# A change to a kernel

A Trainium2 kernel in Tile for eight cores. Each change is traced through the code before it is run; then its result is given, and at the end why.

## The inputs

From the reference program:

~~~python
kernel_name = 'mk_decoder_preln_d1_seqx_r4_eece21'
~~~

The reference program's inputs, by name, type and shape, before any split over the cores:

~~~text
x: bfloat16 [32, 128, 256]
ctx_1024: bfloat16 [32, 128, 256]
L0_attn_Wq: bfloat16 [256, 256]
L0_attn_bq: bfloat16 [256]
L0_attn_Wk: bfloat16 [256, 256]
L0_attn_bk: bfloat16 [256]
L0_attn_Wv: bfloat16 [256, 256]
L0_attn_bv: bfloat16 [256]
L0_attn_Wo: bfloat16 [256, 256]
L0_attn_bo: bfloat16 [256]
L0_xattn_Wq: bfloat16 [256, 256]
L0_xattn_bq: bfloat16 [256]
L0_xattn_Wk: bfloat16 [256, 256]
L0_xattn_bk: bfloat16 [256]
L0_xattn_Wv: bfloat16 [256, 256]
L0_xattn_bv: bfloat16 [256]
L0_xattn_Wo: bfloat16 [256, 256]
L0_xattn_bo: bfloat16 [256]
L0_ffn_router_w: bfloat16 [8, 256]
L0_ffn_expert_weights: bfloat16 [8, 256, 256]
~~~

## The kernel

This version passes the check below.

~~~python
from concourse import bass, mybir
FP = mybir.dt.float32
BF = mybir.dt.bfloat16
ACT = mybir.ActivationFunctionType
ALU = mybir.AluOpType
AX = mybir.AxisListType
EPS = 1e-5
STAGGER = 3
def input_shard_spec():
    ax = ("core_a", "core_b", "hbm")
    return {"x": (ax, None, None), "ctx_1024": (ax, None, None)}
def kernel(tc, ins, outs):
    nc = tc.nc
    out = outs[0]
    B, T, H, NH, E = 4, 128, 256, 16, 8
    import contextlib
    es = contextlib.ExitStack()
    with es:
        cp = es.enter_context(tc.sbuf_pool(name="const", bufs=1))
        wp = es.enter_context(tc.sbuf_pool(name="work", bufs=3))
        psc = es.enter_context(tc.psum_pool(name="psc", bufs=2))
        pmm = es.enter_context(tc.psum_pool(name="pmm", bufs=4))
        def sc_tile(name):
            return psc.tile([128, 1024], FP, name=name, tag="sc")
        def mm_tile(shape, dt, name):
            return pmm.tile(shape, dt, name=name, tag="mm")
        nc.scalar.preload_act_table_set("natural_log_exp_and_others")
        xs = cp.tile([128, B, H], BF, name="xs")
        cs = cp.tile([128, B, H], BF, name="cs")
        xv = ins["x"].rearrange("b p f -> p b f")
        W = {}
        def load_w(name, key, eng):
            w = cp.tile([128, 2, H], BF, name="w_" + name)
            eng.dma_start(out=w[:], in_=ins[key].rearrange("(j p) f -> p j f", p=128))
            W[name] = w
        brow = cp.tile([4, H], BF, name="brow")
        nc.sync.dma_start(out=xs[:, 0:2, :], in_=xv[:, 0:2, :])
        load_w("aq", "L0_attn_Wq", nc.sync)
        nc.sync.dma_start(out=xs[:, 2:4, :], in_=xv[:, 2:4, :])
        load_w("ak", "L0_attn_Wk", nc.sync)
        for i, k in enumerate(["L0_attn_bq", "L0_attn_bk", "L0_attn_bv", "L0_xattn_bv"]):
            (nc.scalar if i < 2 else nc.sync).dma_start(out=brow[i : i + 1, :], in_=ins[k][:].unsqueeze(0))
        nc.sync.dma_start(out=cs[:], in_=ins["ctx_1024"].rearrange("b p f -> p b f"))
        load_w("av", "L0_attn_Wv", nc.sync)
        load_w("xk", "L0_xattn_Wk", nc.sync)
        load_w("xv", "L0_xattn_Wv", nc.sync)
        load_w("ao", "L0_attn_Wo", nc.sync)
        load_w("xq", "L0_xattn_Wq", nc.sync)
        load_w("xo", "L0_xattn_Wo", nc.sync)
        borow = cp.tile([128, 4, H], BF, name="borow")
        nc.gpsimd.memset(borow[:], 0.0)
        for i, k in enumerate(["L0_attn_bo", "L0_xattn_bo", "L0_xattn_bq"]):
            nc.sync.dma_start(out=borow[0:1, i, :], in_=ins[k][:].unsqueeze(0))
        rrow = cp.tile([8, H], BF, name="rrow")
        nc.sync.dma_start(out=rrow[:], in_=ins["L0_ffn_router_w"][:, :])
        we = cp.tile([128, E, 2, H], BF, name="we")
        for q in range(2):
            nc.sync.dma_start(
                out=we[:, 4 * q : 4 * q + 4],
                in_=ins["L0_ffn_expert_weights"][4 * q : 4 * q + 4].rearrange("e (j p) f -> p e j f", p=128),
            )
        idf = cp.tile([128, 128], FP, name="idf")
        ident = cp.tile([128, 128], BF, name="ident")
        nc.gpsimd.memset(idf[:], 1.0)
        nc.gpsimd.affine_select(out=idf[:], in_=idf[:], pattern=[[-1, 128]], compare_op=ALU.is_equal, fill=0.0, base=0, channel_multiplier=1)
        nc.vector.tensor_copy(ident[:], idf[:])
        warm = cp.tile([128, 512], BF, name="warm")
        nc.vector.memset(warm[:], 0.0)
        for i in range(9):
            wps = mm_tile([128, 512], FP, "wps")
            nc.tensor.matmul(wps[:], lhsT=warm[:, 0:128], rhs=warm[:], start=True, stop=True)
        S = cp.tile([128, 16, 16], BF, name="S")
        nc.gpsimd.memset(S[:], 1.0)
        nc.gpsimd.affine_select(out=S[:], in_=S[:], pattern=[[-8, 16], [0, 16]], compare_op=ALU.is_ge, fill=0.0, base=0, channel_multiplier=1)
        nc.gpsimd.affine_select(out=S[:], in_=S[:], pattern=[[8, 16], [0, 16]], compare_op=ALU.is_ge, fill=0.0, base=7, channel_multiplier=-1)
        ml = cp.tile([128, 8], FP, name="ml")
        nc.vector.tensor_reduce(out=ml[:], in_=idf[:].rearrange("p (c l) -> p l c", l=8), axis=AX.X, op=ALU.add)
        mb = cp.tile([128, 128], BF, name="mb")
        nc.gpsimd.memset(mb[:], 0.0)
        nc.gpsimd.affine_select(out=mb[:], in_=mb[:], pattern=[[-1, 128]], compare_op=ALU.is_ge, fill=-30000.0, base=64, channel_multiplier=1)
        nc.gpsimd.affine_select(out=mb[:], in_=mb[:], pattern=[[1, 128]], compare_op=ALU.is_ge, fill=-30000.0, base=64, channel_multiplier=-1)
        e4 = cp.tile([128, 4], FP, name="e4")
        nc.gpsimd.memset(e4[:], 1.0)
        nc.gpsimd.affine_select(out=e4[:], in_=e4[:], pattern=[[-32, 4]], compare_op=ALU.is_ge, fill=0.0, base=0, channel_multiplier=1)
        nc.gpsimd.affine_select(out=e4[:], in_=e4[:], pattern=[[32, 4]], compare_op=ALU.is_ge, fill=0.0, base=15, channel_multiplier=-1)
        meo = cp.tile([128, 2], FP, name="meo")
        nc.vector.tensor_reduce(out=meo[:, 0:1], in_=e4[:], axis=AX.X, op=ALU.add)
        nc.vector.tensor_scalar(out=meo[:, 1:2], in0=meo[:, 0:1], scalar1=-1.0, scalar2=1.0, op0=ALU.mult, op1=ALU.add)
        ones1 = cp.tile([128, 128], BF, name="ones1")
        nc.gpsimd.memset(ones1[:], 0.0)
        nc.gpsimd.memset(ones1[0:1, :], 1.0)
        epsc = cp.tile([128, 1], FP, name="epsc")
        nc.gpsimd.memset(epsc[:], EPS)
        vaug = cp.tile([128, B, NH, 17], BF, name="vaug")
        nc.gpsimd.memset(vaug[:], 1.0)
        bcol = cp.tile([128, 2, 4], FP, name="bcol")
        for j in range(2):
            bp = mm_tile([128, 4], BF, "bp")
            nc.tensor.transpose(bp[:], brow[:4, j * 128 : j * 128 + 128], ident[:4, :4])
            nc.vector.tensor_copy(bcol[:, j, :], bp[:])
        rT = cp.tile([128, 2, E], BF, name="rT")
        bvb = cp.tile([128, 2], BF, name="bvb")
        def late_consts():
            for j in range(2):
                rp = mm_tile([128, E], BF, "rp")
                nc.tensor.transpose(rp[:], rrow[:, j * 128 : j * 128 + 128], ident[:8, :8])
                nc.vector.tensor_copy(rT[:, j, :], rp[:])
            nc.vector.tensor_copy(bvb[:], bcol[:, :, 3])
            ps = mm_tile([1, H], FP, "bops")
            for k in range(2):
                nc.tensor.matmul(ps[:], lhsT=bvb[:, k : k + 1], rhs=W["xo"][:, k, :], start=(k == 0), stop=(k == 1))
            nc.vector.tensor_tensor(out=borow[0:1, 3, :], in0=ps[:], in1=borow[0:1, 1, :], op=ALU.add)
        def layernorm(src, dst, n, name):
            st = wp.tile([128, n, 6], FP, name=name + "st")
            mv = wp.tile([128, n, 2], FP, name=name + "mv")
            rs = wp.tile([128, n], FP, name=name + "rs")
            for i in range(n):
                nc.vector.bn_stats(out=st[:, i, :], in_=src[i])
                nc.vector.bn_aggr(out=mv[:, i, :], in_=st[:, i, :])
            nc.scalar.activation(out=rs[:], in_=mv[:, :, 1], func=ACT.Ln, bias=epsc[:], scale=1.0)
            nc.scalar.activation(out=rs[:], in_=rs[:], func=ACT.Exp, scale=-0.5)
            for i in range(n):
                nc.vector.tensor_scalar(out=dst[i], in0=src[i], scalar1=mv[:, i, 0:1], scalar2=rs[:, i : i + 1], op0=ALU.subtract, op1=ALU.mult)
        def transpose_tok(src, dst, eng):
            tp = mm_tile([128, 2, 128], BF, "tp")
            for j in range(2):
                nc.tensor.transpose(tp[:, j, :], src[:, j * 128 : j * 128 + 128], ident[:])
            if eng == "act":
                nc.scalar.copy(out=dst, in_=tp[:])
            else:
                nc.vector.tensor_copy(dst, tp[:])
        def projT(w, rhs, j, n, name):
            ps = mm_tile([128, n], FP, name)
            for k in range(2):
                r = rhs(k)
                o_ = ps[:] if len(r.shape) == 2 else ps[:].rearrange("p (a b) -> p a b", b=r.shape[2])
                nc.tensor.matmul(o_, lhsT=w[:, k, j * 128 : j * 128 + 128], rhs=r, start=(k == 0), stop=(k == 1))
            return ps
        cT = cp.tile([128, 2, B * T], BF, name="cT")
        xkT = cp.tile([128, 2, 2, B * T], BF, name="xkT")
        def ctx_part():
            for b in range(B):
                transpose_tok(cs[:, b, :], cT[:, :, b * T : b * T + T], "dve")
            for j in range(2):
                ps = projT(W["xk"], lambda k: cT[:, k, :], j, 512, "xkps")
                nc.vector.tensor_scalar(out=xkT[:, j, 0, :], in0=ps[:], scalar1=meo[:, 0:1], scalar2=None, op0=ALU.mult)
                nc.scalar.activation(out=xkT[:, j, 1, :], in_=ps[:], func=ACT.Copy, scale=meo[:, 1:2])
            for b in range(B):
                ps = mm_tile([128, H], FP, "xvps")
                for k in range(2):
                    nc.tensor.matmul(ps[:], lhsT=cT[:, k, b * T : b * T + T], rhs=W["xv"][:, k, :], start=(k == 0), stop=(k == 1))
                nc.scalar.copy(out=vaug[:, b, :, 0:16], in_=ps[:].rearrange("p (h d) -> p h d", d=16))
        xn = cp.tile([128, B, H], BF, name="xn")
        rda = cp.tile([128, 2 * B, NH], BF, name="rda")
        onec = cp.tile([128, 1], BF, name="onec")
        nc.gpsimd.memset(onec[:], 1.0)
        xnT = cp.tile([128, 2, B * T], BF, name="xnT")
        qkT = [cp.tile([128, 4, 256], BF, name=f"qkT{h}") for h in range(2)]
        qk16 = [cp.tile([16, 4, 8, 256], BF, name=f"qk16_{h}") for h in range(2)]
        vT = cp.tile([128, 2, B * T], BF, name="vT")
        def front(h):
            bs = [2 * h, 2 * h + 1]
            layernorm([xs[:, b, :] for b in bs], [xn[:, b, :] for b in bs], 2, "ln1")
            for b in bs:
                transpose_tok(xn[:, b, :], xnT[:, :, b * T : b * T + T], "dve")
            rhs = lambda k: xnT[:, k, h * 256 : h * 256 + 256].rearrange("p (e l) -> p l e", l=8)
            for i, (w, bi) in enumerate((("aq", 0), ("ak", 1))):
                for j in range(2):
                    ps = projT(W[w], rhs, j, 256, "qkps")
                    if j == 0:
                        nc.scalar.activation(out=qkT[h][:, 2 * i + j, :], in_=ps[:], func=ACT.Identity, bias=bcol[:, j, bi : bi + 1])
                    else:
                        nc.vector.tensor_scalar(out=qkT[h][:, 2 * i + j, :], in0=ps[:], scalar1=bcol[:, j, bi : bi + 1], scalar2=None, op0=ALU.add)
            for c in range(8):
                eng = nc.sync if c % 2 == 0 else nc.gpsimd
                eng.dma_start(out=qk16[h][:, :, c, :], in_=qkT[h][16 * c : 16 * c + 16, :, :])
        def attn_v():
            for j in range(2):
                ps = projT(W["av"], lambda k: xnT[:, k, :], j, 512, "avps")
                nc.scalar.activation(out=vT[:, j, :], in_=ps[:], func=ACT.Identity, bias=bcol[:, j, 2:3])
        x1 = [cp.tile([128, H], FP, name=f"x1_{b}") for b in range(B)]
        x2 = [cp.tile([128, H], FP, name=f"x2_{b}") for b in range(B)]
        def attn(b):
            h, o = b // 2, (b % 2) * 16
            et = wp.tile([128, NH, T], BF, name="et")
            for half in range(2):
                sc = sc_tile("sc")
                for i in range(8):
                    e = half * 8 + i
                    q = qk16[h][:, 0:2].rearrange("p j c (l e) -> p (j c l) e", e=32)[:, :, o + e]
                    k = qk16[h][:, 2:4].rearrange("p j c (l e) -> p (j c l) e", e=32)[:, :, o + e]
                    nc.tensor.matmul(sc[:, i * 128 : i * 128 + 128], lhsT=k, rhs=q, start=True, stop=True)
                nc.scalar.activation(out=et[:, half * 8 : half * 8 + 8, :], in_=sc[:].rearrange("p (e a) -> p e a", a=128), func=ACT.Exp, scale=1.0 / 256.0)
                yield
            t1 = wp.tile([128, NH, 64], BF, name="t1")
            t2 = wp.tile([128, NH, 32], BF, name="t2")
            d = wp.tile([128, NH], FP, name="d")
            rd = rda[:, b, :]
            nc.gpsimd.tensor_tensor(out=t1[:], in0=et[:, :, 0:64], in1=et[:, :, 64:128], op=ALU.add)
            yield
            nc.vector.tensor_tensor(out=t2[:], in0=t1[:, :, 0:32], in1=t1[:, :, 32:64], op=ALU.add)
            nc.vector.tensor_reduce(out=d[:], in_=t2[:], axis=AX.X, op=ALU.add)
            with nc.allow_low_precision(reason="weights of a bf16 matmul"):
                nc.vector.reciprocal(rd, d[:])
            yield
            rp = mm_tile([128, NH], FP, "rps")
            for e in range(NH):
                nc.tensor.matmul(rp[:, e : e + 1], lhsT=et[:, e, :], rhs=rd[:, e : e + 1], start=True, stop=True)
            yield
            rm = wp.tile([128, NH, 8], BF, name="rm")
            nc.vector.tensor_tensor(out=rm[:], in0=rp[:].unsqueeze(2).to_broadcast([128, NH, 8]), in1=ml[:].unsqueeze(1).to_broadcast([128, NH, 8]), op=ALU.mult)
            yield
            re = mm_tile([128, 2, T], FP, "re")
            for j in range(2):
                nc.tensor.matmul(re[:, j, :], lhsT=S[:, 8 * j : 8 * j + 8, :].rearrange("p c x -> p (c x)"), rhs=rm[:].rearrange("p e l -> p (e l)"), start=True, stop=True)
            yield
            oT = wp.tile([128, 2, T], BF, name="oT")
            nc.vector.tensor_tensor(out=oT[:], in0=re[:], in1=vT[:, :, b * T : b * T + T], op=ALU.mult)
            yield
            ps = mm_tile([128, H], FP, "wo")
            nc.tensor.matmul(ps[:], lhsT=ones1[:], rhs=borow[:, 0, :], start=True, stop=False)
            nc.tensor.matmul(ps[:], lhsT=ident[:], rhs=xs[:, b, :], start=False, stop=False)
            for k in range(2):
                nc.tensor.matmul(ps[:], lhsT=oT[:, k, :], rhs=W["ao"][:, k, :], start=False, stop=(k == 1))
            nc.scalar.copy(out=x1[b][:], in_=ps[:])
        def xattn(b):
            yield
            xn2 = wp.tile([128, H], BF, name="xn2")
            layernorm([x1[b][:]], [xn2[:]], 1, "ln2")
            yield
            x2T = wp.tile([128, 2, T], BF, name="x2T")
            transpose_tok(xn2[:], x2T[:], "dve")
            yield
            qT = wp.tile([128, 2, T], BF, name="qT")
            ps = mm_tile([128, 2, T], FP, "xqps")
            for j in range(2):
                nc.tensor.matmul(ps[:, j, :], lhsT=borow[:, 2, j * 128 : j * 128 + 128], rhs=ones1[:], start=True, stop=False)
                for k in range(2):
                    nc.tensor.matmul(ps[:, j, :], lhsT=W["xq"][:, k, j * 128 : j * 128 + 128], rhs=x2T[:, k, :], start=False, stop=(k == 1))
            nc.vector.tensor_copy(qT[:], ps[:])
            yield
            ek = wp.tile([128, NH, T], BF, name="ek")
            mbb = mb[:].unsqueeze(1).to_broadcast([128, 4, 128])
            order = []
            for half in range(2):
                sc = sc_tile("sc")
                for bank in range(2):
                    g = 2 * half + bank
                    for i in range(4):
                        j, m = i // 2, i % 2
                        order.append(8 * j + 2 * g + m)
                        rs = slice(32 * g, 32 * g + 32)
                        nc.tensor.matmul(
                            sc[:, bank * 512 + i * 128 : bank * 512 + i * 128 + 128],
                            lhsT=xkT[rs, j, m, b * T : b * T + T],
                            rhs=qT[rs, j, :],
                            start=(i == 0),
                            stop=False,
                            tile_position=(32 * g, 0),
                        )
                for bank in range(2):
                    nc.tensor.matmul(sc[:, bank * 512 : bank * 512 + 512].rearrange("p (a q) -> p a q", q=128), lhsT=ident[:], rhs=mbb, start=False, stop=True)
                nc.scalar.activation(out=ek[:, half * 8 : half * 8 + 8, :], in_=sc[:].rearrange("p (e a) -> p e a", a=128), func=ACT.Exp, scale=0.25)
                yield
            yield
            av = mm_tile([128, NH, 17], FP, "av")
            for s, hd in enumerate(order):
                nc.tensor.matmul(av[:, hd, :], lhsT=ek[:, s, :], rhs=vaug[:, b, hd, :], start=True, stop=True)
            yield
            rd = wp.tile([128, NH], FP, name="rd2")
            nc.vector.reciprocal(rd[:], av[:, :, 16])
            nc.gpsimd.tensor_copy(rda[:, B + b, :], rd[:])
            cx = wp.tile([128, NH, 16], BF, name="cx")
            nc.vector.tensor_tensor(out=cx[:], in0=av[:, :, 0:16], in1=rd[:].unsqueeze(2).to_broadcast([128, NH, 16]), op=ALU.mult)
            yield
            tp = mm_tile([128, 2, 128], BF, "tp")
            cxf = cx[:].rearrange("p h d -> p (h d)")
            for j in range(2):
                nc.tensor.transpose(tp[:, j, :], cxf[:, j * 128 : j * 128 + 128], ident[:])
            cxT = wp.tile([128, 2, T], BF, name="cxT")
            nc.vector.tensor_copy(cxT[:], tp[:])
            yield
            ps = mm_tile([128, H], FP, "wo")
            nc.tensor.matmul(ps[:], lhsT=ones1[:], rhs=borow[:, 3, :], start=True, stop=False)
            for k in range(2):
                nc.tensor.matmul(ps[:], lhsT=cxT[:, k, :], rhs=W["xo"][:, k, :], start=False, stop=(k == 1))
            nc.vector.tensor_tensor(out=x2[b][:], in0=ps[:], in1=x1[b][:], op=ALU.add)
        mine = [cp.tile([128, H], BF, name=f"mine{b}") for b in range(B)]
        every = [cp.tile([128, 8, H], BF, name=f"every{b}") for b in range(B)]
        def ffn(b):
            yield
            xn3 = wp.tile([128, H], BF, name="xn3")
            layernorm([x2[b][:]], [xn3[:]], 1, "ln3")
            yield
            x3T = wp.tile([128, 2, T], BF, name="x3T")
            transpose_tok(xn3[:], x3T[:], "dve")
            yield
            lg = mm_tile([128, E], FP, "lg")
            for k in range(2):
                nc.tensor.matmul(lg[:], lhsT=x3T[:, k, :], rhs=rT[:, k, :], start=(k == 0), stop=(k == 1))
            yield
            m8 = wp.tile([128, 8], FP, name="m8")
            nc.vector.max(out=m8[:], in_=lg[:])
            lm = wp.tile([128, E], FP, name="lm")
            nc.vector.tensor_scalar(out=lm[:], in0=lg[:], scalar1=m8[:, 0:1], scalar2=None, op0=ALU.subtract)
            ex = wp.tile([128, E], FP, name="ex")
            sm = wp.tile([128, 1], FP, name="sm")
            nc.scalar.activation(out=ex[:], in_=lm[:], func=ACT.Exp, accum_out=sm[:])
            yield
            em = wp.tile([128, E], FP, name="em")
            es_ = wp.tile([128, 1], FP, name="es")
            nc.vector.scalar_tensor_tensor(out=em[:], in0=lg[:], scalar=m8[:, 1:2], in1=ex[:], op0=ALU.is_ge, op1=ALU.mult, accum_out=es_[:])
            rr = wp.tile([128, 2], FP, name="rr")
            nc.vector.scalar_tensor_tensor(out=rr[:, 0:1], in0=sm[:], scalar=1e-6, in1=es_[:], op0=ALU.mult, op1=ALU.add)
            nc.vector.tensor_copy(rr[:, 1:2], sm[:])
            nc.vector.reciprocal(rr[:], rr[:])
            gt = wp.tile([128, E], BF, name="gt")
            nc.vector.tensor_scalar(out=gt[:], in0=em[:], scalar1=rr[:, 0:1], scalar2=None, op0=ALU.mult)
            sp = wp.tile([128, E], FP, name="sp")
            sb = wp.tile([128, 1], FP, name="sb")
            nc.vector.scalar_tensor_tensor(out=sp[:], in0=em[:], scalar=rr[:, 0:1], in1=ex[:], op0=ALU.mult, op1=ALU.mult, accum_out=sb[:])
            nc.vector.tensor_tensor(out=sb[:], in0=sb[:], in1=rr[:, 1:2], op=ALU.mult)
            yield
            G = wp.tile([128, E, T], BF, name="G")
            z = wp.tile([128, 2, E, T], BF, name="z")
            for q in range(2):
                gp = mm_tile([128, 4, T], FP, "gp")
                for i in range(4):
                    e = 4 * q + i
                    nc.tensor.matmul(gp[:, i, :], lhsT=gt[:, e : e + 1].to_broadcast([128, 128]), rhs=ident[:], start=True, stop=True)
                nc.scalar.copy(out=G[:, 4 * q : 4 * q + 4, :], in_=gp[:])
            yield
            for j in range(2):
                (nc.vector if j == 0 else nc.gpsimd).tensor_tensor(out=z[:, j], in0=x3T[:, j, :].unsqueeze(1).to_broadcast([128, E, T]), in1=G[:], op=ALU.mult)
            yield
            ps = mm_tile([128, H], FP, "fo")
            for e in range(E):
                for j in range(2):
                    nc.tensor.matmul(ps[:], lhsT=z[:, j, e, :], rhs=we[:, e, j, :], start=(e == 0 and j == 0), stop=(e == E - 1 and j == 1))
            yield
            nc.vector.scalar_tensor_tensor(out=mine[b][:], in0=ps[:], scalar=sb[:], in1=x2[b][:], op0=ALU.add, op1=ALU.add)
        def batch(b):
            yield from attn(b)
            yield from xattn(b)
            yield from ffn(b)
        def run(gens, stagger):
            live, started, step = [], 0, 0
            while started < len(gens) or live:
                if started < len(gens) and step >= started * stagger:
                    live.append(gens[started])
                    started += 1
                for g in list(live):
                    if next(g, StopIteration) is StopIteration:
                        live.remove(g)
                step += 1
        front(0)
        front(1)
        attn_v()
        ctx_part()
        late_consts()
        run([batch(b) for b in range(B)], STAGGER)
        fl = cp.tile([128, 4], FP, name="fl")
        fi = cp.tile([1, 1], mybir.dt.int32, name="fi")
        nc.vector.tensor_reduce(out=fl[:, 0:1], in_=rda[:].rearrange("p a h -> p (a h)"), axis=AX.X, op=ALU.min)
        nc.vector.tensor_reduce(out=fl[:, 1:2], in_=rda[:].rearrange("p a h -> p (a h)"), axis=AX.X, op=ALU.max)
        nc.vector.tensor_scalar(out=fl[:, 2:3], in0=fl[:, 0:1], scalar1=1e-30, scalar2=None, op0=ALU.is_lt)
        flb = cp.tile([128, 1], BF, name="flb")
        nc.vector.scalar_tensor_tensor(out=flb[:], in0=fl[:, 1:2], scalar=1e25, in1=fl[:, 2:3], op0=ALU.is_gt, op1=ALU.max)
        fps = mm_tile([1, 1], FP, "fps")
        nc.tensor.matmul(fps[:], lhsT=flb[:], rhs=onec[:], start=True, stop=True)
        nc.vector.tensor_copy(fi[:], fps[:])
        bad = nc.values_load(fi[:], min_val=0, max_val=128)
        with tc.If(bad > 0):
            for b in range(B):
                nc.vector.memset(mine[b][:], 0.0)
                nc.scalar.copy(out=mine[b][:], in_=x2[b][:])
        ov = out.rearrange("(r b) p f -> b p r f", b=B)
        with tc.collective(replica_groups=[list(range(8))], shared_outs=[e[:] for e in every], sems=4) as cc:
            for b in range(B):
                inc = cc.remote_dma_broadcast_einops(every[b][:], mine[b][:], remote_sem=cc.sems[b], repeat="R p f -> S p R f")
                cc.wait_inc(cc.sems[b], inc, acquire=[every[b][:]])
        for b in range(B):
            nc.sync.dma_start(out=ov[b], in_=every[b][:])
~~~

## The check

Each version is built for the chip and then run in the instruction-level simulator with its race detector on. The run must end, and the outputs must be finite and agree with the reference within bounds. A version can fail by a data race, a semaphore race, a deadlock, NaN or inf, wrong values, a read of memory that it has not written, or a refusal by the build. The simulator fills memory that was never written with NaN and refuses most reads of bytes that still belong to an earlier tile. Tile gives a tile its slot at its first write; tiles of one tag take their slots in the order in which the code first writes them, while other ready work may be reordered; a deadlock over slots is found when the kernel is built.

## Change 1, to the kernel above

~~~diff
--- before.py
+++ after.py
@@ -285,8 +285,8 @@
             for k in range(2):
                 nc.tensor.matmul(ps[:], lhsT=cxT[:, k, :], rhs=W["xo"][:, k, :], start=False, stop=(k == 1))
             nc.vector.tensor_tensor(out=x2[b][:], in0=ps[:], in1=x1[b][:], op=ALU.add)
-        mine = [cp.tile([128, H], BF, name=f"mine{b}") for b in range(B)]
-        every = [cp.tile([128, 8, H], BF, name=f"every{b}") for b in range(B)]
+        mine = [cp.tile([128, H + (2 if b == 3 else 0)], BF, name=f"mine{b}") for b in range(B)]
+        every = [cp.tile([128, 8, H + (2 if b == 3 else 0)], BF, name=f"every{b}") for b in range(B)]
         def ffn(b):
             yield
             xn3 = wp.tile([128, H], BF, name="xn3")
@@ -338,7 +338,7 @@
                 for j in range(2):
                     nc.tensor.matmul(ps[:], lhsT=z[:, j, e, :], rhs=we[:, e, j, :], start=(e == 0 and j == 0), stop=(e == E - 1 and j == 1))
             yield
-            nc.vector.scalar_tensor_tensor(out=mine[b][:], in0=ps[:], scalar=sb[:], in1=x2[b][:], op0=ALU.add, op1=ALU.add)
+            nc.vector.scalar_tensor_tensor(out=mine[b][:, 0:H], in0=ps[:], scalar=sb[:], in1=x2[b][:], op0=ALU.add, op1=ALU.add)
         def batch(b):
             yield from attn(b)
             yield from xattn(b)
@@ -366,18 +366,27 @@
         nc.vector.tensor_scalar(out=fl[:, 2:3], in0=fl[:, 0:1], scalar1=1e-30, scalar2=None, op0=ALU.is_lt)
         flb = cp.tile([128, 1], BF, name="flb")
         nc.vector.scalar_tensor_tensor(out=flb[:], in0=fl[:, 1:2], scalar=1e25, in1=fl[:, 2:3], op0=ALU.is_gt, op1=ALU.max)
-        fps = mm_tile([1, 1], FP, "fps")
-        nc.tensor.matmul(fps[:], lhsT=flb[:], rhs=onec[:], start=True, stop=True)
-        nc.vector.tensor_copy(fi[:], fps[:])
-        bad = nc.values_load(fi[:], min_val=0, max_val=128)
-        with tc.If(bad > 0):
-            for b in range(B):
-                nc.vector.memset(mine[b][:], 0.0)
-                nc.scalar.copy(out=mine[b][:], in_=x2[b][:])
+        nc.vector.tensor_copy(mine[3][:, H : H + 1], flb[:])
+        nc.vector.tensor_copy(mine[3][:, H + 1 : H + 2], flb[:])
         ov = out.rearrange("(r b) p f -> b p r f", b=B)
         with tc.collective(replica_groups=[list(range(8))], shared_outs=[e[:] for e in every], sems=4) as cc:
             for b in range(B):
                 inc = cc.remote_dma_broadcast_einops(every[b][:], mine[b][:], remote_sem=cc.sems[b], repeat="R p f -> S p R f")
                 cc.wait_inc(cc.sems[b], inc, acquire=[every[b][:]])
         for b in range(B):
-            nc.sync.dma_start(out=ov[b], in_=every[b][:])
+            nc.sync.dma_start(out=ov[b], in_=every[b][:, :, 0:H])
+        fps = mm_tile([1, 8], FP, "fps")
+        nc.tensor.matmul(fps[:], lhsT=onec[:], rhs=every[3][:, :, H], start=True, stop=True)
+        nc.vector.tensor_reduce(out=fi[:], in_=fps[:], axis=AX.X, op=ALU.max)
+        bad = nc.values_load(fi[:], min_val=0, max_val=1024)
+        with tc.If(bad > 0):
+            for b in range(B):
+                nc.vector.memset(mine[b][:], 0.0)
+                nc.scalar.copy(out=mine[b][:, 0:H], in_=x2[b][:])
+            with tc.collective(replica_groups=[list(range(8))], shared_outs=[e[:] for e in every], sems=1) as cc:
+                tot = 0
+                for b in range(B):
+                    tot += cc.remote_dma_broadcast_einops(every[b][:], mine[b][:], remote_sem=cc.sems[0], repeat="R p f -> S p R f")
+                cc.wait_inc(cc.sems[0], tot, acquire=[e[:] for e in every])
+            for b in range(B):
+                nc.sync.dma_start(out=ov[b], in_=every[b][:, :, 0:H])
~~~

### Trace

1. The hunks, in order.
 - `mine` and `every`: b = 3 becomes [128, 258] and [128, 8, 258] in BF; the other three keep 256. Pool `cp`, separate names.
 - The `ffn` end writes `mine[b][:, 0:H]`.
 - The old flag matmul, `values_load` and `If` before the collective go. Two copies of `flb` into columns 256 and 257 of `mine[3]` replace them.
 - The output DMA reads `every[b][:, :, 0:H]`.
 - After it: `fps` [1, 8] of tag "mm", a matmul over `every[3][:, :, H]`, a max reduce into `fi`, `values_load` with `max_val=1024`, and an `If`. The `If` holds the fallback writes, a second collective with `sems=1`, and four more output DMAs.

2. Shapes and space. `mine[3]` grows by 4 bytes per partition and `every[3]` by 8 × 4 = 32. The large holders are `qk16` (2 × 16 KiB), `every` (about 16 KiB), the weights (8 KiB plus 8 KiB of `we`), `x1` and `x2` (8 KiB) and the `work` pool (roughly 75 KiB at three slots). The sum is near 170 KiB, far from the roughly 208 KiB usable.

3. Is every byte of `mine[3]` written before the broadcast reads `mine[b][:]`? Columns 0..255 come from `ffn(3)`. Column 256 comes from `tensor_copy(mine[3][:, H : H + 1], flb[:])`, and column 257 from its twin. For b = 0, 1, 2 the width is 256 and `0:H` covers it. No NaN column is sent. All writers are VectorE, and the tile's history makes the send wait for both regions. The copies are [128, 1] BF into SBUF at byte offsets 512 and 514, multiples of the 2-byte element, which satisfies the start rule.

4. Do the widths match in `"R p f -> S p R f"`? For b = 3 the source is [128, 258] and the destination [128, 8, 258]: f = 258 on both sides and R = 8. For b = 0 f = 256. The increment is not written out as a number: `inc = cc.remote_dma_broadcast_einops(...)` returns it and `cc.wait_inc(cc.sems[b], inc, ...)` uses it. A row of 516 bytes is no smaller than the 512-byte row. A hidden size rule of the helper is not printed.

5. The output DMA. `every[b][:, :, 0:H]` is [128, 8, 256], row step 258 for b = 3, and `ov[b]` is "p r f" with 128, 8, 256. Shapes agree. Dim 0 is still the partition; later steps stay inside the row (7 × 258 + 256 = 2062 of 2064 elements). Dtypes are as they were.

6. Does the flag need to be the same on all cores? A collective inside an `If` would hang if only some cores entered it. Formerly each core chose locally, with no collective inside. Now core c sends its `flb` to slot c of everyone's `every[3]`, and every core computes from all eight slots. For one core with one bad partition, each core's `fps` is 1 in that slot and 0 in the others; the max is 1 everywhere. All enter or none does. The concern about mixed branches ends here.

7. Flag matmul. `lhsT=onec[:]` is [128, 1] BF and `rhs=every[3][:, :, H]` is [128, 8] BF, with step 258 elements, starting at byte 512. K = 128, output [1, 8] FP, 32 bytes in one bank, `start=True`. Contraction adds the 128 partitions, at most 128 per slot. The read follows `cc.wait_inc(cc.sems[3], inc, acquire=[every[3][:]])`, which hands all eight slots to Tile, so the matmul is ordered after the arrivals. `onec` is memset early.

8. Reduce into `fi`. Input is [1, 8] FP in PSUM, read by VectorE, which may read PSUM; output is [1, 1] int32 in SBUF. The old code cast an FP count into the same `fi` with `tensor_copy`; the new instruction casts in a reduce. Values are integers of at most 128, exact in the engine's fp32. Could the low-precision check refuse it? The only guarded line printed is `reciprocal` into BF. A maximum accumulates no rounding, and the destination is 4 bytes wide, but the builder's test is not printed, so a small doubt stays. PSUM slot: "mm" has four slots, and `fps` is written last, after every generator finished; its predecessors are all consumed, so no slot cycle forms.

9. `values_load` with a 0..1024 range covers 0..128. `fi` is written by the reduce before the load, and Tile orders that. On usual data `rda` holds reciprocals of the attention sums of 128 exponentials and of the cross-attention sums, which should be moderate against the two bounds. `fl[:, 2:3]` tests below 1e-30 and `flb` tests above 1e25; neither should hold. Then `flb` = 0, `bad` = 0, and the `If` is skipped. The output then comes from the first collective: the same sums as before, moved ahead of the test.

10. If instead the inputs trip the flag: first trip b = 0 memsets `mine[0]`, then ScalarE copies `x2[0]` over it. Does that write overtake the first broadcast's read of `mine[0]`? The read is a traced access of `mine[b][:]`, so the write waits on it as WAR under Tile. That wait concerns the local send's completion; `wait_inc` alone would only show arrivals. The send's tracking is inside the collective helper and not printed. For b = 3 the memset covers 258 columns and the copy 256, so columns 256 and 257 go out as 0.

11. Second collective: may a fast core write `every[b]` while a slow peer still reads it for the first output DMA or for the `fps` matmul? The peer declares `shared_outs=[e[:] for e in every]`, and a collective has ready signals for which its peers wait, so a sender is held until the receiver has released those tiles. The peer's readers precede its own collective in the trace. That orders the reuse, as far as the printed lines reach.

12. Semaphores there. `tot` adds four increments; the single `cc.wait_inc(cc.sems[0], tot, ...)` waits for all four, then reads all. No intermediate threshold exists for a different increment to meet. In the first collective each b has its own semaphore, one wait apiece. The final DMAs rewrite `ov[b]` after the earlier DMAs to the same DRAM; Tile tracks that WAW, and completion waits order it rather than queue position.

13. Build side of a collective inside `tc.If`. Instructions in an `If` are scheduled as one unit. Entry signals for peers stay inside the branch, and step 6 makes the branch uniform. Whether the builder accepts the nesting is not shown; nothing printed forbids it. The removed `If` took with it no wait that the first collective needs: `mine` now has its writes from VectorE alone.

14. Weighing. The widened tiles are fully written, the increments follow their own returns, and the branch is uniform. The riskiest new access is the matmul's read of `every[3][:, :, H]`, bytes written by remote cores; `acquire=[every[3][:]]` on the wait for `cc.sems[3]` closes it. Residual risk: refusal of a collective nested in the `If`, or of the int32 reduce, then a race or hang in the second exchange should it run. A pass is forecast.

Verdict before the run: it passes the check (chance of passing: 70 in 100).

### Result

The version passed the check.

## Why change 1 passed

A near version was refused by the build:

~~~text
ValueError: Not accumulating in float32! This might be a precision bug. Fix or silence `with nc.allow_low_precision(reason=...):`
~~~

From that version to this one:

~~~diff
--- before.py
+++ after.py
@@ -378,5 +378,5 @@
         fps = mm_tile([1, 8], FP, "fps")
         nc.tensor.matmul(fps[:], lhsT=onec[:], rhs=every[3][:, :, H], start=True, stop=True)
-        nc.vector.tensor_reduce(out=fi[:], in_=fps[:], axis=AX.X, op=ALU.add)
+        nc.vector.tensor_reduce(out=fi[:], in_=fps[:], axis=AX.X, op=ALU.max)
         bad = nc.values_load(fi[:], min_val=0, max_val=1024)
         with tc.If(bad > 0):
~~~

The most fragile line was the reduce that turns eight per-core counts into one branch value:

`nc.vector.tensor_reduce(out=fi[:], in_=fps[:], axis=AX.X, op=ALU.max)`

Its output `fi` is int32. The near version differs only here, with `op=ALU.add`, and the build refused it with "Not accumulating in float32!". The message names no line, but the one differing line fixes it. The rule is the builder's and comes from the message: an add reduce must accumulate in float32 unless `allow_low_precision` wraps it. The max into the same int32 tile was accepted. The branch needs only `bad > 0`, and counts are not negative, so max serves as well as add.

The other risks close in the code. Columns H and H+1 of `mine[3]` are written by the two `tensor_copy` lines before the broadcast reads the whole tile. `cc.wait_inc` holds no engine; `acquire=[every[b][:]]` is what makes the flag matmul's read wait for the count. Every core reads all eight slots, so all cores take the same arm and the collective inside the `If` cannot be entered by some cores only. On ordinary data `flb` should be 0 and the second exchange is likely skipped; its execution is not shown by this result.

On a chip. No chip run of this version is shown, and a pass in the simulator leaves that open.

The trace in hindsight. The forecast was right. Step 8 decided it: it asked whether the low-precision check would refuse the int32 reduce and closed on "A maximum accumulates no rounding", leaving a doubt about the builder's test. The pass and the near version's message settle that doubt.

Step 2 is false in "roughly 75 KiB": the `work` tiles sum to about 22 KiB, so three slots take about 66 KiB. With the remaining constants the total still lands near 170 KiB.

Step 12's "waits for all four, then reads all" is false of `wait_inc`: it executes no wait here, and later accesses of the acquired tiles wait.

Step 13's doubt, a collective nested in the `If`, is settled for the build. Steps 10 and 11 rested on unprinted helper code; their branch was likely not run.

To carry over. When a flag's cast into an int32 tile changes from a copy to a reduce, check the reduce operation: this builder refused an add into int32 and accepted a max. Where a collective moves into an `If`, check that the condition is computed from data identical on every core.
